# A change to a kernel

A Trainium2 kernel in Tile for eight cores. Each change is traced through the code before it is run; then its result is given, and at the end why.

## The inputs

From the reference program:

~~~python
kernel_name = 'mk_adj_preln_d1_adj_r2_12b02e'
~~~

The reference program's inputs, by name, type and shape, before any split over the cores:

~~~text
x: bfloat16 [8, 1024, 256]
adj: bfloat16 [8, 1024, 1024]
L0_gnn_W1: bfloat16 [512, 256]
L0_gnn_b1: bfloat16 [512]
L0_gnn_gamma: bfloat16 [512]
L0_gnn_beta: bfloat16 [512]
L0_gnn_W2: bfloat16 [256, 512]
L0_gnn_b2: bfloat16 [256]
~~~

## The kernel

This version passes the check below.

~~~python
from concourse import bass, mybir
import concourse.tile as tile
from concourse.masks import make_identity
from concourse.libnrt import get_dma_mask_from_physical, logical_to_physical_core_id, PhysicalAddress
F32 = mybir.dt.float32
BF16 = mybir.dt.bfloat16
I32 = mybir.dt.int32
ACT = mybir.ActivationFunctionType
OP = mybir.AluOpType
ENG = mybir.EngineType
MESH = ("core_a", "core_b", "hbm")
P = 128
KB = 8
D = 256
HID = 512
EPS = 1e-5
TINY = 1.1754944e-38
def input_shard_spec():
    return {"x": (MESH, None, None), "adj": (MESH, None, None)}
def kernel(tc, ins, outs):
    nc = tc.nc
    x, adj = ins["x"], ins["adj"]
    W1, b1 = ins["L0_gnn_W1"], ins["L0_gnn_b1"]
    gamma, beta = ins["L0_gnn_gamma"], ins["L0_gnn_beta"]
    W2, b2 = ins["L0_gnn_W2"], ins["L0_gnn_b2"]
    out = outs[0]
    out_v = out.rearrange("r (k p) d -> p r k d", p=P)
    pe, dve, act, pool = nc.tensor, nc.vector, nc.scalar, nc.gpsimd
    with (
        tc.sbuf_pool(name="sb", bufs=1) as sb,
        tc.sbuf_pool(name="wk", bufs=3) as wk,
        tc.psum_pool(name="ps", bufs=1) as ps,
    ):
        every = [sb.tile([P, 8, D], BF16, name=f"every{k}") for k in range(KB)]
        y = [sb.tile([P, D], BF16, name=f"y{k}") for k in range(KB)]
        x_sb = sb.tile([P, KB, D], BF16, name="x_sb")
        adj_sb = [sb.tile([P, KB, D], BF16, name=f"adj{q}") for q in range(4)]
        x_v = x[0].rearrange("(k p) d -> p k d", p=P)
        adj_v = adj[0].rearrange("(k p) e -> p k e", p=P)
        b1_sb = sb.tile([4, P], BF16, name="b1_sb")
        gamma_b = sb.tile([P, HID], BF16, name="gamma_b")
        w2_sb = sb.tile([P, 2, HID], BF16, name="w2_sb")
        wrow = sb.tile([P, 1024], BF16, name="wrow")
        beta_b = sb.tile([P, HID], BF16, name="beta_b")
        b2_b = sb.tile([P, D], BF16, name="b2_b")
        ident = sb.tile([P, P], BF16, name="ident")
        ones = sb.tile([P, 1], BF16, name="ones")
        epsc = sb.tile([P, 1], F32, name="epsc")
        junkw = sb.tile([P, 512], BF16, name="junkw")
        h_sb = sb.tile([P, KB, D + 8], BF16, name="h_sb")
        mv = sb.tile([P, KB, 2], F32, name="mv")
        rs = sb.tile([P, KB], F32, name="rs")
        nmr = sb.tile([P, KB], F32, name="nmr")
        H = sb.tile([P, KB, 1024], BF16, name="H")
        HT = sb.tile([P, KB, 1024], BF16, name="HT")
        deg = sb.tile([P, KB], F32, name="deg")
        Be = sb.tile([P, KB], F32, name="Be")
        m1 = sb.tile([P, KB, D], BF16, name="m1")
        Ds = sb.tile([P, KB], F32, name="Ds")
        Dr = sb.tile([P, KB], F32, name="Dr")
        Dn = sb.tile([P, KB], F32, name="Dn")
        Dnh = sb.tile([P, KB], BF16, name="Dnh")
        Dnb = sb.tile([P, 1024], F32, name="Dnb")
        Dc = sb.tile([P, 2, KB], F32, name="Dc")
        rows = sb.tile([1, 3, HID], BF16, name="rows")
        orow = sb.tile([1, P], BF16, name="orow")
        dprod = sb.tile([P, KB, 1024], BF16, name="dprod")
        nwmean = sb.tile([P, 2], F32, name="nwmean")
        vec = sb.tile([P, 4], F32, name="vec")
        w1t = sb.tile([P, 2, HID], BF16, name="w1t")
        w2g = sb.tile([P, 2, HID], BF16, name="w2g")
        w2n = sb.tile([P, 2, HID], BF16, name="w2n")
        wsum = sb.tile([P, 2], F32, name="wsum")
        w2c = sb.tile([P, 4, D], BF16, name="w2c")
        vcol = sb.tile([P, 2], F32, name="vcol")
        vch = sb.tile([P, 2], BF16, name="vch")
        v_b = sb.tile([P, D], F32, name="v_b")
        base = sb.tile([P, KB, D], F32, name="base")
        xb = sb.tile([P, KB, D], F32, name="xb")
        tT = sb.tile([P, 2, 1024], BF16, name="tT")
        rT = sb.tile([P, 4, 1024], BF16, name="rT")
        r2T = sb.tile([P, 4, 1024], BF16, name="r2T")
        xw2 = sb.tile([P, KB, D], BF16, name="xw2")
        mean = sb.tile([P, KB], F32, name="mean")
        var = sb.tile([P, KB], F32, name="var")
        rstd = sb.tile([P, KB], F32, name="rstd")
        m2 = sb.tile([P, KB, D], BF16, name="m2")
        Hb = lambda k, e: H[:, k, e * P : (e + 1) * P]
        b1c = lambda hb: vec[:, hb : hb + 1]
        def acc(shape, name, dt=F32):
            return ps.tile(shape, dt, name=name, tag="acc", bufs=6)
        def side(shape, name, dt=F32):
            return ps.tile(shape, dt, name=name, tag="side", bufs=2)
        def load(eng, t, src):
            eng.dma_start(out=t, in_=src)
        def bn(k):
            st = wk.tile([P, 6], F32, name="bst")
            dve.bn_stats(st[:], x_sb[:, k, :])
            return st
        def aggr(k, st):
            dve.bn_aggr(mv[:, k, :], st[:])
        def ln_root(lo, hi):
            act.activation(rs[:, lo:hi], mv[:, lo:hi, 1], ACT.Abs_reciprocal_sqrt, bias=epsc[:])
            pool.tensor_scalar(nmr[:, lo:hi], mv[:, lo:hi, 0], -1.0, None, OP.mult)
        def ln_coef(lo, hi):
            pool.tensor_tensor(nmr[:, lo:hi], nmr[:, lo:hi], rs[:, lo:hi], OP.mult)
        def norm_pool(k):
            pool.tensor_scalar(h_sb[:, k, 0:D], x_sb[:, k, :], rs[:, k : k + 1], nmr[:, k : k + 1], OP.mult, OP.add)
            pool.tensor_scalar(h_sb[:, k, 0:D], h_sb[:, k, 0:D], 0.0, None, OP.max)
        def norm_act(k):
            act.activation(h_sb[:, k, 0:D], x_sb[:, k, :], ACT.Relu, bias=nmr[:, k : k + 1], scale=rs[:, k : k + 1])
        def norm_dve(k):
            dve.tensor_scalar(h_sb[:, k, 0:D], x_sb[:, k, :], rs[:, k : k + 1], nmr[:, k : k + 1], OP.mult, OP.add)
            dve.tensor_scalar(h_sb[:, k, 0:D], h_sb[:, k, 0:D], 0.0, None, OP.max)
        def compare(q):
            dve.tensor_scalar(H[:, :, q * D : (q + 1) * D], adj_sb[q][:], 0.0, None, OP.not_equal)
        def transpose_load(g):
            c, e = g // 2 * 512, g % 2 * 4
            nc.sync.dma_start_transpose(out=HT[:, e : e + 4, c : c + 512], in_=adj[0, c : c + 512, e * P : (e + 4) * P])
        def transpose_compare(g):
            c, e = g // 2 * 512, g % 2 * 4
            dve.tensor_scalar(HT[:, e : e + 4, c : c + 512], HT[:, e : e + 4, c : c + 512], 0.0, None, OP.not_equal)
        sps = {}
        def s_mm(e, lo, hi):
            if lo == 0:
                sps[e] = acc([P, D + 1], "sp")
            for k in range(lo, hi):
                pe.matmul(sps[e][:], lhsT=Hb(k, e), rhs=h_sb[:, k, 0 : D + 1], start=k == 0, stop=k == KB - 1)
        def s_out(e):
            dve.tensor_scalar(deg[:, e : e + 1], sps[e][:, D : D + 1], 1.0, None, OP.max)
            dve.reciprocal(Be[:, e : e + 1], deg[:, e : e + 1])
            act.activation(m1[:, e, :], sps[e][:, 0:D], ACT.Copy, scale=Be[:, e : e + 1])
        def d_row(k):
            dve.scalar_tensor_tensor(dprod[:, k, :], H[:, k, :], 1.0, wrow[:], OP.mult, OP.mult, accum_out=Dc[:, 0, k : k + 1])
        def d_prod(eng, k, lo=0, hi=1024):
            eng.tensor_tensor(dprod[:, k, lo:hi], H[:, k, lo:hi], wrow[:, lo:hi], OP.mult)
        def d_sum(k, lo=0, hi=1024):
            act.activation(dprod[:, k, lo:hi], dprod[:, k, lo:hi], ACT.Copy, accum_out=Dc[:, lo // 512, k : k + 1])
        tps = {}
        def t_mm(ch, db, lo, hi):
            if lo == 0:
                tps[ch, db] = acc([P, 512], "tps")
            for e in range(lo, hi):
                pe.matmul(tps[ch, db][:], lhsT=m1[:, e, db * P : (db + 1) * P], rhs=HT[:, e, ch * 512 : (ch + 1) * 512], start=e == 0, stop=e == KB - 1)
        def t_out(ch, db):
            cs = slice(ch * 512, (ch + 1) * 512)
            dve.tensor_tensor(tT[:, db, cs], tps[ch, db][:], Dnb[:, cs], OP.mult)
        def dn_row(ch):
            dps = side([P, 512], "dps")
            for j in range(4):
                k = ch * 4 + j
                pe.matmul(dps[:, j * P : (j + 1) * P], lhsT=Dnh[:, k : k + 1].to_broadcast([P, P]), rhs=ident[:], start=j == 0, stop=j == 3)
            act.copy(Dnb[:, ch * 512 : (ch + 1) * 512], dps[:])
        def r_group(ch, hb):
            cs = slice(ch * 512, (ch + 1) * 512)
            rps = acc([P, 512], "rps")
            for db in range(2):
                pe.matmul(rps[:], lhsT=w1t[:, db, hb * P : (hb + 1) * P], rhs=tT[:, db, cs], start=db == 0, stop=db == 1)
            act.activation(rT[:, hb, cs], rps[:], ACT.Relu, bias=b1c(hb))
            dve.tensor_tensor(r2T[:, hb, cs], rT[:, hb, cs], rT[:, hb, cs], OP.mult)
        def stats(ch):
            ks = slice(ch * 4, ch * 4 + 4)
            stat = side([P, 2, 4], "stat")
            for q, src in ((0, rT), (1, r2T)):
                for j in range(4):
                    k = ch * 4 + j
                    for hb in range(4):
                        pe.matmul(stat[:, q, j : j + 1], lhsT=src[:, hb, k * P : (k + 1) * P], rhs=ones[:], start=q == 0 and j == 0 and hb == 0, stop=q == 1 and j == 3 and hb == 3)
            dve.tensor_scalar(mean[:, ks], stat[:, 0, :], 1.0 / HID, None, OP.mult)
            dve.tensor_tensor(var[:, ks], mean[:, ks], mean[:, ks], OP.mult)
            dve.scalar_tensor_tensor(var[:, ks], stat[:, 1, :], 1.0 / HID, var[:, ks], OP.mult, OP.subtract)
            dve.tensor_scalar(var[:, ks], var[:, ks], 0.0, None, OP.max)
            act.activation(rstd[:, ks], var[:, ks], ACT.Abs_reciprocal_sqrt, bias=epsc[:])
        def xw2_mm(k):
            xps = acc([P, D], "xps")
            for hb in range(4):
                pe.matmul(xps[:], lhsT=rT[:, hb, k * P : (k + 1) * P], rhs=w2c[:, hb, :], start=hb == 0, stop=hb == 3)
            return xps
        def xw2_out(k, xps):
            if k % 2 == 0:
                act.activation(xw2[:, k, :], xps[:], ACT.Copy, scale=rstd[:, k : k + 1])
            else:
                dve.tensor_scalar(xw2[:, k, :], xps[:], rstd[:, k : k + 1], None, OP.mult)
        mps = {}
        def m_mm(e, lo, hi):
            if lo == 0:
                mps[e] = (side if e == 1 else acc)([P, D], "mps")
            for k in range(lo, hi):
                pe.matmul(mps[e][:], lhsT=Hb(k, e), rhs=xw2[:, k, :], start=k == 0, stop=k == KB - 1)
        def m_out(e):
            dve.scalar_tensor_tensor(m2[:, e, :], mps[e][:], Be[:, e : e + 1], v_b[:], OP.mult, OP.add)
        with tc.manual_schedule(engines={ENG.SP, ENG.PE, ENG.DVE, ENG.Activation, ENG.Pool}):
            row = lambda v: v.rearrange("(o d) -> o d", o=1)
            load(nc.sync, x_sb[:, 0:2, :], x_v[:, 0:2, :])
            load(nc.sync, x_sb[:, 2:4, :], x_v[:, 2:4, :])
            load(nc.sync, adj_sb[0][:], adj_v[:, :, 0:D])
            load(nc.sync, x_sb[:, 4:8, :], x_v[:, 4:8, :])
            load(nc.sync, adj_sb[1][:], adj_v[:, :, D : 2 * D])
            load(nc.sync, rows[:, 0:2, :].rearrange("o a d -> o (a d)"), adj[0, 0:1, :])
            load(nc.sync, rows[:, 2, :], row(gamma))
            load(nc.sync, b1_sb[:], b1.rearrange("(a p) -> a p", p=P))
            for q in range(2, 4):
                load(nc.sync, adj_sb[q][:], adj_v[:, :, q * D : (q + 1) * D])
            transpose_load(0)
            transpose_load(1)
            load(nc.sync, w2_sb[:], W2.rearrange("(a p) d -> p a d", p=P))
            transpose_load(2)
            transpose_load(3)
            nc.sync.dma_start_transpose(out=w1t[:], in_=W1[:, :])
            load(nc.sync, beta_b[:], row(beta).to_broadcast([P, HID]))
            load(nc.sync, b2_b[:], row(b2).to_broadcast([P, D]))
            dve.memset(junkw[:], 0.0)
            dve.memset(epsc[:], EPS)
            act.activation(rstd[:, 0:1], epsc[:], ACT.Abs_reciprocal_sqrt, bias=epsc[:])
            dve.memset(orow[:], 1.0)
            make_identity(nc, ident[:])
            pool.memset(h_sb[:, :, D : D + 1], 1.0)
            pool.memset(ones[:], 1.0)
            pool.memset(Dc[:], 0.0)
            def warm(n):
                wps = side([P, 512], "wps")
                for i in range(n):
                    pe.matmul(wps[:], lhsT=junkw[:, 0:P], rhs=junkw[:], start=True, stop=True)
            warm(11)
            st = {}
            st[0], st[1] = bn(0), bn(1)
            aggr(0, st[0])
            aggr(1, st[1])
            ln_root(0, 2)
            st[2] = bn(2)
            ln_coef(0, 2)
            norm_act(0)
            st[3] = bn(3)
            aggr(2, st[2])
            aggr(3, st[3])
            ln_root(2, 4)
            norm_act(1)
            compare(0)
            ln_coef(2, 4)
            norm_act(2)
            norm_pool(3)
            st[4], st[5] = bn(4), bn(5)
            aggr(4, st[4])
            aggr(5, st[5])
            ln_root(4, 6)
            st[6] = bn(6)
            ln_coef(4, 6)
            norm_act(4)
            norm_pool(5)
            compare(1)
            st[7] = bn(7)
            aggr(6, st[6])
            aggr(7, st[7])
            ln_root(6, 8)
            ln_coef(6, 8)
            norm_act(6)
            norm_dve(7)
            for k in range(4):
                s_mm(0, k, k + 1)
                s_mm(1, k, k + 1)
            s_mm(2, 0, 4)
            s_mm(3, 0, 4)
            for i, dst in enumerate((wrow[:, 0:512], wrow[:, 512:1024], gamma_b[:])):
                bps = (acc if i == 2 else side)([P, 512], "bps")
                pe.matmul(bps[:], lhsT=orow[:], rhs=rows[:, i, :], start=True, stop=True)
                act.copy(dst, bps[:])
            vps = acc([P, 4], "vps", BF16)
            pe.transpose(vps[:], b1_sb[:], ident[0:4, 0:4])
            act.copy(vec[:], vps[:])
            for e in range(4):
                s_mm(e, 4, KB)
            for k in range(5, KB):
                d_prod(pool, k, 0, 512)
            compare(2)
            s_out(0)
            s_out(1)
            compare(3)
            s_out(2)
            s_out(3)
            for k in range(5, KB):
                d_prod(pool, k, 512, 1024)
            d_prod(pool, 4)
            for e in range(4, KB):
                s_mm(e, 0, KB)
            d_prod(dve, 2)
            transpose_compare(0)
            s_out(4)
            d_sum(2)
            d_prod(dve, 3)
            s_out(5)
            d_sum(3)
            for k in range(5, KB):
                d_sum(k, 0, 512)
            s_out(6)
            s_out(7)
            transpose_compare(1)
            d_row(0)
            d_row(1)
            for k in range(5, KB):
                d_sum(k, 512, 1024)
            d_sum(4)
            transpose_compare(2)
            dve.tensor_tensor(Ds[:], Dc[:, 0, :], Dc[:, 1, :], OP.add)
            dve.tensor_scalar(Dr[:], Ds[:], TINY, None, OP.max)
            dve.reciprocal(Dr[:], Dr[:])
            dve.scalar_tensor_tensor(Dn[:], Ds[:], 0.0, Dr[:], OP.is_gt, OP.mult)
            dve.tensor_copy(Dnh[:], Dn[:])
            transpose_compare(3)
            t_mm(0, 0, 0, 4)
            t_mm(0, 1, 0, 4)
            t_mm(0, 0, 4, 8)
            t_mm(0, 1, 4, 8)
            t_mm(1, 0, 0, 4)
            t_mm(1, 1, 0, 4)
            dn_row(0)
            t_out(0, 0)
            t_out(0, 1)
            dn_row(1)
            t_mm(1, 0, 4, 8)
            t_mm(1, 1, 4, 8)
            t_out(1, 0)
            t_out(1, 1)
            for a in range(2):
                pool.tensor_tensor(w2g[:, a, :], w2_sb[:, a, :], gamma_b[:], OP.mult)
                act.activation(w2n[:, a, :], w2g[:, a, :], ACT.Copy, accum_out=wsum[:, a : a + 1])
            act.mul(nwmean[:], wsum[:], -1.0 / HID)
            for a in range(2):
                act.activation(w2n[:, a, :], w2g[:, a, :], ACT.Identity, bias=nwmean[:, a : a + 1])
                nc.sync.dma_start_transpose(out=w2c[:, :, a * P : (a + 1) * P], in_=w2n[:, a, :])
            vprod = []
            for a in range(2):
                t = sb.tile([P, HID], F32, name=f"vprod{a}")
                pool.tensor_tensor(t[:], w2_sb[:, a, :], beta_b[:], OP.mult)
                vprod.append(t)
            pool.tensor_tensor(xb[:], x_sb[:], b2_b[:].unsqueeze(1).to_broadcast([P, KB, D]), OP.add)
            pool.tensor_tensor(base[:], xb[:], h_sb[:, :, 0:D], OP.add)
            for hb in range(4):
                r_group(0, hb)
            r_group(1, 0)
            r_group(1, 1)
            stats(0)
            r_group(1, 2)
            r_group(1, 3)
            for a in range(2):
                act.activation(vprod[a][:], vprod[a][:], ACT.Copy, accum_out=vcol[:, a : a + 1])
            act.copy(vch[:], vcol[:])
            for k in range(4):
                xw2_out(k, xw2_mm(k))
            stats(1)
            for k in range(4, 8):
                xw2_out(k, xw2_mm(k))
            m_mm(0, 0, 4)
            vps2 = side([P, D], "vps2")
            for a in range(2):
                pe.matmul(vps2[:, a * P : (a + 1) * P], lhsT=vch[:, a : a + 1].to_broadcast([P, P]), rhs=ident[:], start=a == 0, stop=a == 1)
            act.copy(v_b[:], vps2[:])
            m_mm(1, 0, 4)
            m_mm(2, 0, 4)
            for e in range(3):
                m_mm(e, 4, 8)
                m_out(e)
            for e in range(3, KB):
                m_mm(e, 0, KB)
                m_out(e)
            for k in range(KB):
                yps = acc([P, D], "yps")
                for e in range(KB):
                    pe.matmul(yps[:], lhsT=HT[:, e, k * P : (k + 1) * P], rhs=m2[:, e, :], start=e == 0, stop=e == KB - 1)
                dve.scalar_tensor_tensor(y[k][:], yps[:], Dn[:, k : k + 1], base[:, k, :], OP.mult, OP.add)
        with tc.collective(replica_groups=[list(range(8))], shared_outs=[t[:] for t in every], sems=KB) as cc:
            for arm in tc.SwitchCoreId([ENG.Pool, ENG.SP], n=256):
                rank = arm.logical % 8
                src = int(arm) % 128
                dst = logical_to_physical_core_id(arm.logical - rank, arm.node_id_4, trn_type="TRN2")
                if rank == 0:
                    cc.wait_entry_barrier(synchronizes=[t[:] for t in every])
                    inc = 0
                    for r in range(1, 8):
                        other = logical_to_physical_core_id(arm.logical + r, arm.node_id_4, trn_type="TRN2")
                        inc += get_dma_mask_from_physical(other, dst).bit_count()
                    for k in range(2):
                        nc.sync.dma_start(out=out_v[:, 0, k, :], in_=y[k][:])
                    for k in range(KB):
                        if k >= 2:
                            nc.sync.dma_start(out=out_v[:, 0, k, :], in_=y[k][:])
                        cc.wait_inc(cc.sems[k], inc, acquire=[every[k][:]])
                        nc.sync.dma_start(out=out_v[:, 1:8, k, :], in_=every[k][:, 1:8, :])
                else:
                    pa = PhysicalAddress.from_phys(dst, node_id=arm.node_id_4)
                    mask = get_dma_mask_from_physical(src, dst)
                    for k in range(KB):
                        cc.remote_dma(
                            every[k][:, rank, :], y[k][:], remote_sem=cc.sems[k],
                            pid=pa.pnc, routing_id=pa.rid, dma_engine_mask=mask,
                        )
~~~

## The check

Each version is built for the chip and then run in the instruction-level simulator with its race detector on. The run must end, and the outputs must be finite and agree with the reference within bounds. A version can fail by a data race, a semaphore race, a deadlock, NaN or inf, wrong values, a read of memory that it has not written, or a refusal by the build. The simulator fills memory that was never written with NaN and refuses most reads of bytes that still belong to an earlier tile. Tile gives a tile its slot at its first write; tiles of one tag take their slots in the order in which the code first writes them, while other ready work may be reordered; a deadlock over slots is found when the kernel is built.

## Change 1, to the kernel above

~~~diff
--- before.py
+++ after.py
@@ -104,9 +104,6 @@
             pool.tensor_scalar(nmr[:, lo:hi], mv[:, lo:hi, 0], -1.0, None, OP.mult)
         def ln_coef(lo, hi):
             pool.tensor_tensor(nmr[:, lo:hi], nmr[:, lo:hi], rs[:, lo:hi], OP.mult)
-        def norm_pool(k):
-            pool.tensor_scalar(h_sb[:, k, 0:D], x_sb[:, k, :], rs[:, k : k + 1], nmr[:, k : k + 1], OP.mult, OP.add)
-            pool.tensor_scalar(h_sb[:, k, 0:D], h_sb[:, k, 0:D], 0.0, None, OP.max)
         def norm_act(k):
             act.activation(h_sb[:, k, 0:D], x_sb[:, k, :], ACT.Relu, bias=nmr[:, k : k + 1], scale=rs[:, k : k + 1])
         def norm_dve(k):
@@ -227,39 +224,35 @@
             aggr(0, st[0])
             aggr(1, st[1])
             ln_root(0, 2)
-            st[2] = bn(2)
             ln_coef(0, 2)
             norm_act(0)
-            st[3] = bn(3)
+            st[2], st[3] = bn(2), bn(3)
             aggr(2, st[2])
             aggr(3, st[3])
             ln_root(2, 4)
+            ln_coef(2, 4)
             norm_act(1)
+            norm_act(2)
             compare(0)
-            ln_coef(2, 4)
-            norm_act(2)
-            norm_pool(3)
             st[4], st[5] = bn(4), bn(5)
+            norm_dve(3)
             aggr(4, st[4])
             aggr(5, st[5])
             ln_root(4, 6)
-            st[6] = bn(6)
             ln_coef(4, 6)
             norm_act(4)
-            norm_pool(5)
-            compare(1)
-            st[7] = bn(7)
+            st[6], st[7] = bn(6), bn(7)
             aggr(6, st[6])
             aggr(7, st[7])
             ln_root(6, 8)
             ln_coef(6, 8)
+            norm_act(5)
             norm_act(6)
+            compare(1)
             norm_dve(7)
-            for k in range(4):
+            for k in range(KB):
                 s_mm(0, k, k + 1)
                 s_mm(1, k, k + 1)
-            s_mm(2, 0, 4)
-            s_mm(3, 0, 4)
             for i, dst in enumerate((wrow[:, 0:512], wrow[:, 512:1024], gamma_b[:])):
                 bps = (acc if i == 2 else side)([P, 512], "bps")
                 pe.matmul(bps[:], lhsT=orow[:], rhs=rows[:, i, :], start=True, stop=True)
@@ -267,38 +260,38 @@
             vps = acc([P, 4], "vps", BF16)
             pe.transpose(vps[:], b1_sb[:], ident[0:4, 0:4])
             act.copy(vec[:], vps[:])
-            for e in range(4):
-                s_mm(e, 4, KB)
             for k in range(5, KB):
                 d_prod(pool, k, 0, 512)
-            compare(2)
+            s_mm(2, 0, KB)
+            s_mm(3, 0, KB)
             s_out(0)
             s_out(1)
+            compare(2)
+            s_out(2)
             compare(3)
-            s_out(2)
             s_out(3)
+            for e in range(4, KB):
+                s_mm(e, 0, KB)
+            d_sum(5, 0, 512)
             for k in range(5, KB):
                 d_prod(pool, k, 512, 1024)
-            d_prod(pool, 4)
-            for e in range(4, KB):
-                s_mm(e, 0, KB)
+            d_row(0)
+            s_out(4)
+            d_sum(6, 0, 512)
+            transpose_compare(0)
             d_prod(dve, 2)
-            transpose_compare(0)
-            s_out(4)
+            s_out(5)
+            d_sum(7, 0, 512)
+            d_row(1)
+            s_out(6)
             d_sum(2)
-            d_prod(dve, 3)
-            s_out(5)
-            d_sum(3)
-            for k in range(5, KB):
-                d_sum(k, 0, 512)
-            s_out(6)
             s_out(7)
+            d_sum(5, 512, 1024)
             transpose_compare(1)
-            d_row(0)
-            d_row(1)
-            for k in range(5, KB):
+            d_row(3)
+            d_row(4)
+            for k in range(6, KB):
                 d_sum(k, 512, 1024)
-            d_sum(4)
             transpose_compare(2)
             dve.tensor_tensor(Ds[:], Dc[:, 0, :], Dc[:, 1, :], OP.add)
             dve.tensor_scalar(Dr[:], Ds[:], TINY, None, OP.max)
~~~

### Trace

1. The diff in order, without judgement.
 - Hunk 1 deletes the helper `norm_pool`, which wrote `h_sb[:, k, 0:D]` on Pool.
 - Hunk 2 reorders the layer-norm front: `bn(2)` and `bn(3)` become adjacent, as do `bn(6)` and `bn(7)`. `ln_coef(2, 4)` moves up, `norm_pool(3)` becomes `norm_dve(3)`, `norm_pool(5)` becomes `norm_act(5)`, and `compare(1)` moves after `norm_act(6)`. It touches tag `bst` (3 slots), `mv`, `rs`, `nmr`, `h_sb`, `H`.
 - The end of hunk 2 makes `s_mm(0..1)` run over all eight k at once and removes `s_mm(2, 0, 4)` and `s_mm(3, 0, 4)` (tag `acc`, 6 banks).
 - Hunk 3 issues `s_mm(2, 0, KB)` and `s_mm(3, 0, KB)` after the `bps` and `vps` uses. It reorders `compare(2)`, `compare(3)` and the `s_out` calls, drops `d_prod(pool, 4)`, `d_prod(dve, 3)`, `d_sum(3)` and `d_sum(4)`, adds `d_row(3)` and `d_row(4)`, and spreads the `d_sum` calls (`dprod`, `Dc`).

2. Does any call to the deleted helper remain? The calls were `norm_pool(3)` and `norm_pool(5)`, and both lines are removed. No other line names it.

3. Is each of the eight slices of `h_sb` still written before its first read? The new list is act 0, act 1, act 2, dve 3, act 4, act 5, act 6, dve 7. Column D comes from `pool.memset(h_sb[:, :, D : D + 1], 1.0)`, unchanged and earlier. The first reader, `s_mm(0, 0, 1)`, stands after `norm_dve(7)`. All 257 columns of every k have a writer ahead.

4. Do the coefficients precede their use? For k=3, `ln_root(2, 4)` writes `rs[:, 2:4]` on ACT and `nmr[:, 2:4]` on Pool. `ln_coef(2, 4)` multiplies `nmr` on Pool, and `norm_dve(3)` follows in the text. For k=5, `ln_root(4, 6)` and `ln_coef(4, 6)` stand well before `norm_act(5)`. For k=1, the pair (0, 2) was completed before `norm_act(0)`. `mv` for 6 and 7 comes from `aggr(6)` and `aggr(7)` before `ln_root(6, 8)`. These are cross-engine reads on tiles, so Tile places the waits. Pool's back-to-back `nmr` operations stay on the same partitions, and the Trainium skill's GPSIMD page gives each core its own 16 partitions, so the warning about reading another core's output does not apply.

5. Can tag `bst` with three slots block? `bn(0)` and `bn(1)` take slots 0 and 1, and `aggr(0)`, `aggr(1)` release them. `bn(2)` takes slot 2 and `bn(3)` reuses a released slot. `aggr(2)` and `aggr(3)` precede `bn(4)` and `bn(5)`, and `aggr(4)`, `aggr(5)` precede `bn(6)` and `bn(7)`. Two are live at most. Every reader of an earlier tile stands before the write that needs its slot.

6. Is `H` ready for each matmul? `compare(0)` fills columns 0 to 255, used by e=0 and 1. `compare(1)` fills 256 to 511 for e=2 and 3, and stands before `norm_dve(7)`, hence before `s_mm(2, 0, KB)`. `compare(2)` and `compare(3)` fill 512 to 1023 and stand before `for e in range(4, KB)`. No matmul precedes its comparison.

7. Do the six `acc` banks suffice, given that a cycle would be a deadlock? First writes in order: sp0, sp1, the third `bps`, `vps`, sp2, sp3. That is exactly six. The seventh, sp4, is written after `s_out(0)` to `s_out(3)` and after both ACT copies. On DVE, `s_out(0)` follows `norm_dve(7)` and waits only for sp0, whose PE work is ahead of sp4. On ACT, the copies of `bps` and `vps` precede `s_out(0)`. sp5, sp6 and sp7 likewise take released banks. The later `tps` tiles come after `s_out(7)`. The queues have no backward edge.

8. And the two `side` banks? `wps`, `bps` 0 and `bps` 1 come in that order. `bps` 1 reuses the bank of `wps`, whose only accessors are the earlier warm matmuls. This closes.

9. Could the interleaving of `s_mm(0, k, k + 1)` with `s_mm(1, k, k + 1)` spoil accumulation? Each `sp` is [128, 257] fp32, 1028 bytes, in a bank of its own. `start=k == 0` is issued once per tile. The PSUM page of the Trainium skill confines the clearing of written bits to the output's bank, so the groups cannot erase each other. The single call `s_mm(2, 0, KB)` has start at 0 and stop at 7, the same flags as two halves.

10. Are all degree sums in `Dc` still produced? k=0, 1, 3, 4: `d_row`, full 1024 columns into `Dc[:, 0, k]`. k=2: `d_prod(dve, 2)` then `d_sum(2)`, with lo=0, into `Dc[:, 0, 2]`. k=5: `d_sum(5, 0, 512)` into `Dc[:, 0, 5]` and `d_sum(5, 512, 1024)` into `Dc[:, 1, 5]`. k=6 and 7: first halves separately, second halves from `for k in range(6, KB)`. `Dc[:, 1, 0:5]` keeps zero from `pool.memset(Dc[:], 0.0)`. Eight sums are complete, none doubled.

11. Does each `d_sum` follow its product? The Pool loop over columns 0 to 511 stands before `s_mm(2, 0, KB)`, ahead of `d_sum(5, 0, 512)`. It reads `wrow[:, 0:512]`, copied by ACT earlier, and `H` columns from `compare(0)` and `compare(1)`. The Pool loop over 512 to 1023 stands after `compare(3)` and before `d_sum(5, 512, 1024)`. `d_sum(5, 0, 512)` now precedes that second product in the text, but the columns are disjoint. `d_prod(dve, 2)` precedes `d_sum(2)`.

12. Are the new operands legal? `norm_dve(3)` and `d_row(3)`, `d_row(4)` use SBUF operands starting at partition 0, so the different-quadrant VectorE hang cannot arise. The accumulator output is fp32 `Dc`. ACT's `norm_act(5)` takes [128, 1] fp32 scale and bias. No Pool operation touches PSUM.

13. Does anything downstream lack a writer? `s_out(0)` to `s_out(7)` are all present, so `m1` and `Be` are whole. `transpose_compare(0)` to `(3)` each occur once, before `t_mm(0, 0, 0, 4)`. The line forming `Ds` follows every `d_sum` and `d_row`. The collective is untouched.

14. Could values shift enough to fail? k=3 and k=4 now sum in the DVE instruction rather than through bf16 `dprod` on ACT. The products are `wrow` entries times 0 or 1, so each is exactly a bf16 value in either form. Normalising k=3 on DVE rounds to bf16 before the maximum as Pool did. k=5 on ACT rounds once. Differences are at rounding size.

15. Forecast: no fault was met. The riskiest place is the first write of sp4 with all six `acc` banks taken, closed by `s_out(0)` and the ACT copies standing before it. Next is the coverage of `Dc`, closed by the count in step 10. The change should pass.

Verdict before the run: it passes the check (chance of passing: 93 in 100).

### Result

The version passed the check.

## Why change 1 passed

A near version read memory that it had not written, or went out of bounds:

~~~text
concourse.bass_interp.WorkerFailure: Worker process crashed during simulation: 1 (exit code 1), 2 (exit code 1), 3 (exit code 1), 4 (exit code 1), 5 (exit code 1), 6 (exit code 1), 7 (exit code 1), 8 (exit code 1)
Worker 1 raised RuntimeError: Attempt to read data for sbuf tensor H_138 (id: 41) accessed memory that's uninitialized
(The other workers' errors are in this exception's `raised`, and on stderr.)
~~~

From that version to this one:

~~~diff
--- before.py
+++ after.py
@@ -263,6 +263,6 @@
             for k in range(5, KB):
                 d_prod(pool, k, 0, 512)
-            for e in range(2, KB):
-                s_mm(e, 0, KB)
+            s_mm(2, 0, KB)
+            s_mm(3, 0, KB)
             s_out(0)
             s_out(1)
@@ -271,4 +271,6 @@
             compare(3)
             s_out(3)
+            for e in range(4, KB):
+                s_mm(e, 0, KB)
             d_sum(5, 0, 512)
             for k in range(5, KB):
~~~

The place that could break most easily is the matmuls for `e` 4 to 7 against the comparisons that fill the right half of `H`. `Hb(k, e)` is `H[:, k, e * P : (e + 1) * P]`, so `e` of 4 and 5 read columns 512 to 767, written by `compare(2)`, and `e` of 6 and 7 read columns 768 to 1023, written by `compare(3)`. In this version `for e in range(4, KB):` stands after both comparisons, and `s_mm(2, 0, KB)` and `s_mm(3, 0, KB)`, ahead of them, read only columns 256 to 511 from `compare(1)`.

The near version ran `for e in range(2, KB):` at the earlier place, before `compare(2)` and `compare(3)`. A dependency is drawn only to writes already traced, so nothing made those matmuls wait for comparisons that came later in the text. All eight workers crashed; the one error printed, Worker 1's, names `H_138` and uninitialized memory. It gives no columns, but the repair moves only the matmuls for `e` 4 to 7, and these read columns 512 to 1023, which had no writer above them in the near version.

The rule comes from the code's order and Tile's tracing of accesses, with the message showing the failed read; the simulator fills unwritten memory with NaN.

On a chip. No chip run of this version is shown, and a pass in the simulator leaves that open.

The trace in hindsight. The forecast was right. Step 6 decided it: it set each comparison's columns beside the matmuls that read them and placed `compare(2)` and `compare(3)` before the loop from 4, which is exactly the line pair the near version had the other way round. Its map of columns recounts correctly, as do the eight sums of step 10 and the six banks of step 7. The pass settles the doubts on slots, on `Dc` and on rounding for these inputs. The trace ranked the `acc` banks as the riskiest place, while the near failure lay in `H`; step 6 had already closed that.

To carry over. When a reordering moves matmuls past the operations that fill their operand piece by piece, list for each loop index the columns it reads and check that their writer stands earlier in the text.
